# A change to a kernel

A Trainium2 kernel in Tile for eight cores. Each change is traced through the code before it is run; then its result is given, and at the end why.

## The inputs

From the reference program:

~~~python
kernel_name = 'mk_prb_d1_jaxref_r2_e63069'
_drawn_inputs = setup_float32
def setup_float32(seed: int=0):
    np.random.seed(seed)
    _w = jnp.asarray
    def _L0_attn_setup():
        import jax, jax.numpy as jnp
        import numpy as np
        B, N, DM, H = (1, 1024, 512, 16)
        CURV = 1.0
        key = jax.random.key(0)
        ks = jax.random.split(key, 5)
        s = 1.0 / np.sqrt(DM)
        x = jax.random.normal(ks[0], (B, N, DM), dtype=jnp.float32)
        Wq = jax.random.uniform(ks[1], (DM, DM), jnp.float32, -s, s)
        Wk = jax.random.uniform(ks[2], (DM, DM), jnp.float32, -s, s)
        Wv = jax.random.uniform(ks[3], (DM, DM), jnp.float32, -s, s)
        Wo = jax.random.uniform(ks[4], (DM, DM), jnp.float32, -s, s)
        return {'x': x, 'Wq': Wq, 'Wk': Wk, 'Wv': Wv, 'Wo': Wo}
    _L0_attn_in = _L0_attn_setup()
    def _L0_ffn_setup():
        import jax, jax.numpy as jnp
        import numpy as np
        INT4_QMAX = 7.0
        def simulate_quantize_int4(w):
            scale = jnp.max(jnp.abs(w)) / INT4_QMAX
            q = jnp.clip(jnp.round(w / scale), -8.0, 7.0)
            return q * scale
        key = jax.random.key(0)
        k_x, k_w, k_bias, k_a, k_b = jax.random.split(key, 5)
        d_in, features, rank = (512, 512, 16)
        x = jax.random.normal(k_x, (4, 4096, d_in), dtype=jnp.float32)
        kernel = jax.random.normal(k_w, (d_in, features), dtype=jnp.float32)
        bias = jax.random.normal(k_bias, (features,), dtype=jnp.float32)
        a = jax.random.normal(k_a, (d_in, rank), dtype=jnp.float32) * (1.0 / np.sqrt(d_in))
        b = jax.random.normal(k_b, (rank, features), dtype=jnp.float32) * 0.01
        return {'x': x, 'kernel': kernel, 'bias': bias, 'a': a, 'b': b}
    _L0_ffn_in = _L0_ffn_setup()
    _d = {'L0_attn_x': _L0_attn_in['x'], 'L0_attn_Wq': _L0_attn_in['Wq'], 'L0_attn_Wk': _L0_attn_in['Wk'], 'L0_attn_Wv': _L0_attn_in['Wv'], 'L0_attn_Wo': _L0_attn_in['Wo'], 'L0_ffn_kernel': _L0_ffn_in['kernel'], 'L0_ffn_bias': _L0_ffn_in['bias'], 'L0_ffn_a': _L0_ffn_in['a'], 'L0_ffn_b': _L0_ffn_in['b']}
    _x0 = _d['L0_attn_x']
    _d['L0_attn_x'] = jax.random.normal(jax.random.fold_in(jax.random.key(0), 1), (8, 1024, 512), dtype=_x0.dtype)
    del _x0
    return _d
def setup_float32(seed=0):
    import zlib
    import numpy as np
    out = dict(_drawn_inputs(seed))
    spreads = {}
    factors = {'L0_attn_Wq': 8.0,
     'L0_attn_Wk': 8.0,
     'L0_attn_Wv': 8.0,
     'L0_attn_Wo': 8.0,
     'L0_ffn_a': 8.0,
     'L0_ffn_b': 8.0}
    for name, (base, spread) in spreads.items():
        noise = np.random.default_rng([zlib.crc32(name.encode()), seed]).standard_normal(out[name].shape)
        drawn = base * np.exp(spread * noise) if base else spread * noise
        out[name] = jnp.asarray(drawn.astype(out[name].dtype))
    for name, factor in factors.items():
        out[name] = (out[name] * factor).astype(out[name].dtype)
    return out
def setup_inputs():
    return {k: jnp.asarray(v).astype(jnp.bfloat16) for k, v in setup_float32(0).items()}
~~~

## The kernel

This version passes the check below.

~~~python
from contextlib import ExitStack
import concourse.bass as bass
import concourse.tile as tile
from concourse import mybir
from concourse.libnrt import PhysicalAddress, get_dma_mask_from_physical, logical_to_physical_core_id
from concourse.masks import make_identity
A = mybir.ActivationFunctionType
ALU = mybir.AluOpType
AX = mybir.AxisListType
F32 = mybir.dt.float32
BF = mybir.dt.bfloat16
ET = mybir.EngineType
NT = 8
H = 16
HD = 32
EPS = 1e-5
CHUNKS = [(0, 512), (512, 256), (768, 128), (896, 128)]
def input_shard_spec():
    return {"L0_attn_x": (("core_a", "core_b", "hbm"), None, None)}
def chip_peer_phys(arm, rank):
    base = arm.logical - arm.logical % 8
    return logical_to_physical_core_id(base + rank, arm.node_id_4)
def kernel(tc, ins, outs):
    nc = tc.nc
    x_in = ins["L0_attn_x"]
    out = outs[0]
    pe, dve, act, pool = nc.tensor, nc.vector, nc.scalar, nc.gpsimd
    with tc.sbuf_pool(name="const", bufs=1) as cp, \
         tc.sbuf_pool(name="work", bufs=2) as wp, \
         tc.sbuf_pool(name="att", bufs=4) as ap_, \
         tc.psum_pool(name="ps", bufs=2) as sp, \
         tc.psum_pool(name="po", bufs=1) as pp:
        act.preload_act_table(A.Sqrt)
        def stile(dtype, name):
            n = 1024 if dtype == F32 else 2048
            return sp.tile([128, n], dtype, name=name, tag="S")
        def mtile(dtype, name):
            return pp.tile([128, 512 if dtype == F32 else 1024], dtype, name=name, tag="M", bufs=3)
        idt = cp.tile([128, 128], BF, name="idt")
        make_identity(nc, idt[:])
        epst = cp.tile([128, 1], F32, name="epst")
        dve.memset(epst[:], EPS)
        m1 = cp.tile([128, 1], F32, name="m1")
        dve.memset(m1[:], -1.0)
        x_sb = cp.tile([128, NT, 512], BF, name="x_sb")
        xv = x_in[0].rearrange("(t p) d -> p t d", p=128)
        w0 = cp.tile([128, 3, 512], BF, name="w0")
        w_sb = {}
        def load_x(t):
            nc.sync.dma_start(out=x_sb[:, t:t + 2, :], in_=xv[:, t:t + 2, :])
        load_x(0)
        for i, nm in enumerate(("q", "k", "v")):
            nc.sync.dma_start(out=w0[:, i, :], in_=ins[f"L0_attn_W{nm}"][0:128, :])
        for t in range(2, NT, 2):
            load_x(t)
        for nm, tg in (("q", "r"), ("k", "z"), ("v", "z2")):
            w_sb[nm] = cp.tile([128, 3, 512], BF, name=f"w{nm}")
            nc.sync.dma_start(out=w_sb[nm][:],
                              in_=ins[f"L0_attn_W{nm}"][128:512, :].rearrange("(t p) d -> p t d", p=128))
        w_sb["o"] = wp.tile([128, 4, 512], BF, name="wo", tag="OT", bufs=1)
        nc.sync.dma_start(out=w_sb["o"][:], in_=ins["L0_attn_Wo"].rearrange("(t p) d -> p t d", p=128))
        kws = []
        for i in range(2):
            kws.append(wp.tile([128, 1024], BF, name=f"kw{i}", tag="ob"))
            nc.sync.dma_start(out=kws[i][:].rearrange("p (t d) -> p t d", t=2),
                              in_=ins["L0_ffn_kernel"][256 * i:256 * i + 256, :].rearrange("(t p) d -> p t d", p=128))
        la = cp.tile([128, 4, 16], BF, name="la")
        nc.sync.dma_start(out=la[:], in_=ins["L0_ffn_a"].rearrange("(t p) r -> p t r", p=128))
        lb = cp.tile([16, 512], BF, name="lb")
        nc.sync.dma_start(out=lb[:], in_=ins["L0_ffn_b"][:, :])
        biasr = cp.tile([128, 512], BF, name="biasr")
        dve.memset(biasr[:], 0.0)
        nc.sync.dma_start(out=biasr[0:1, :], in_=ins["L0_ffn_bias"].rearrange("(o f) -> o f", o=1))
        feat2 = [cp.tile([128, NT, 2, 4, 64], BF, name=f"feat{i}") for i in range(2)]
        vneg = cp.tile([128, NT, H, 33], BF, name="vneg")
        mblk = cp.tile([128, 8, 2, 66], BF, name="mblk")
        ones = cp.tile([128, 128], BF, name="ones")
        ones0 = cp.tile([128, 128], BF, name="ones0")
        def fill_feat(f):
            pool.memset(f[:, :, :, :, 38:63], 0.0)
            pool.memset(f[:, :, 0, :, 32:34], 1.0)
            pool.memset(f[:, :, 1, :, 34:36], 1.0)
            pool.memset(f[:, :, :, :, 63:64], 1.0)
        def fill_rest():
            pool.memset(vneg[:, :, :, 32:33], -1.0)
            pool.memset(mblk[:], 0.0)
            fill_feat(feat2[1])
            pool.memset(ones[:], 1.0)
            pool.memset(ones0[:], 0.0)
            pool.memset(ones0[0:1, :], 1.0)
        fill_feat(feat2[0])
        WT = cp.tile([128, 4, 4, 384], BF, name="WT")
        WoT = cp.tile([128, 4, 512], BF, name="WoT")
        def wtrans0():
            pt = stile(BF, "ptw")
            for i in range(3):
                for kt in range(4):
                    pe.transpose(pt[:, (kt * 3 + i) * 128:(kt * 3 + i + 1) * 128],
                                 w0[:, i, kt * 128:(kt + 1) * 128], idt[:])
            yield
            act.copy(WT[:, :, 0, :], pt[:, 0:1536].rearrange("p (k c) -> p k c", k=4))
            yield
        def wtrans(hq):
            for k2 in (0, 2):
                pt = mtile(BF, "ptw")
                for i, nm in enumerate(("q", "k", "v")):
                    for k in range(2):
                        pe.transpose(pt[:, (k * 3 + i) * 128:(k * 3 + i + 1) * 128],
                                     w_sb[nm][:, hq - 1, (k2 + k) * 128:(k2 + k + 1) * 128], idt[:])
                yield
                dve.tensor_copy(WT[:, k2:k2 + 2, hq, :], pt[:, 0:768].rearrange("p (k c) -> p k c", k=2))
        xnT = cp.tile([128, 4, 1024], BF, name="xnT")
        mvs, xns = {}, {}
        def ln_stats(t2):
            mv = mvs[t2] = cp.tile([128, 2, 2], F32, name=f"mv{t2}")
            for t in range(t2, t2 + 2):
                st = wp.tile([128, 6], F32, name="st")
                dve.bn_stats(st[:], x_sb[:, t, :])
                dve.bn_aggr(mv[:, t - t2, :], st[:])
            act.activation(mv[:, :, 1], mv[:, :, 1], A.Sqrt, bias=epst[:])
        def ln_norm(t2):
            mv = mvs[t2]
            xn = xns[t2] = wp.tile([128, 2, 512], BF, name="xn", tag="xs", bufs=4)
            rs = wp.tile([128, 2], F32, name="rs")
            dve.reciprocal(rs[:], mv[:, :, 1])
            nm_ = wp.tile([128, 2], F32, name="nm_")
            dve.scalar_tensor_tensor(nm_[:], mv[:, :, 0], -1.0, rs[:], ALU.mult, ALU.mult)
            for t in range(2):
                (dve, pool)[t].tensor_scalar(xn[:, t, :], x_sb[:, t2 + t, :], rs[:, t:t + 1], nm_[:, t:t + 1],
                                             ALU.mult, ALU.add)
        def xn_transpose(t2):
            xn = xns[t2]
            pt = mtile(BF, "pt")
            for kt in range(4):
                for t in range(2):
                    pe.transpose(pt[:, (kt * 2 + t) * 128:(kt * 2 + t + 1) * 128],
                                 xn[:, t, kt * 128:(kt + 1) * 128], idt[:])
            yield
            (dve.tensor_copy if t2 == 6 else act.copy)(
                xnT[:, :, t2 * 128:(t2 + 2) * 128], pt[:].rearrange("p (k t) -> p k t", k=4))
            yield
        QK = [cp.tile([128, 2, 1024], BF, name=f"QK{i}") for i in range(8)]
        qk_sb = [cp.tile([128, NT, 8, 32], BF, name=f"qk{i}") for i in range(2)]
        n2all = cp.tile([128, 4, NT, 8], F32, name="n2all")
        def feature_mm(hq, t2):
            ps = stile(F32, "pqkv")
            for t in range(2):
                for kt in range(4):
                    pe.matmul(ps[:, t * 512:t * 512 + 384], xnT[:, kt, (t2 + t) * 128:(t2 + t + 1) * 128],
                              WT[:, kt, hq, :], start=(kt == 0), stop=(kt == 3))
            yield
            pv = ps[:].rearrange("p (t c) -> p t c", t=2)
            sl = slice(t2, t2 + 2)
            act.copy(qk_sb[hq % 2][:, sl].rearrange("p t h d -> p t (h d)"), pv[:, :, 0:256])
            act.activation(vneg[:, sl, hq * 4:hq * 4 + 4, 0:32],
                           pv[:, :, 256:384].rearrange("p t (h d) -> p t h d", d=32), A.Copy, scale=-1.0)
            yield
        def feature_mm1(hq, t):
            ps = mtile(F32, "pqkv")
            for kt in range(4):
                pe.matmul(ps[:, 0:384], xnT[:, kt, t * 128:(t + 1) * 128],
                          WT[:, kt, hq, :], start=(kt == 0), stop=(kt == 3))
            yield
            act.copy(qk_sb[hq % 2][:, t].rearrange("p h d -> p (h d)"), ps[:, 0:256])
            act.activation(vneg[:, t, hq * 4:hq * 4 + 4, 0:32],
                           ps[:, 256:384].rearrange("p (h d) -> p h d", d=32), A.Copy, scale=-1.0)
        def feature_vec(hq, t0, n):
            f = feat2[hq % 2]
            sl = slice(t0, t0 + n)
            qk = qk_sb[hq % 2][:, sl]
            sq = wp.tile([128, 4, 8, 32], BF, name="sq", tag="xs", bufs=4)
            dve.tensor_tensor(sq[:, 0:n], qk, qk, ALU.mult)
            n2 = n2all[:, hq, sl, :]
            dve.tensor_reduce(n2, sq[:, 0:n], AX.X, ALU.add)
            am = wp.tile([128, 4, 8], F32, name="am")
            dve.tensor_scalar(am[:, 0:n, 0:4], n2[:, :, 0:4], 0.5, -0.5, ALU.mult, ALU.add)
            dve.tensor_scalar(am[:, 0:n, 4:8], n2[:, :, 4:8], -0.5, 0.5, ALU.mult, ALU.add)
            al = wp.tile([128, 4, 8], F32, name="al")
            dve.reciprocal(al[:, 0:n], am[:, 0:n])
            hl = wp.tile([128, 4, 8, 2], BF, name="hl")
            dve.tensor_copy(hl[:, 0:n, :, 0], al[:, 0:n])
            dve.tensor_tensor(hl[:, 0:n, :, 1], al[:, 0:n], hl[:, 0:n, :, 0], ALU.subtract)
            for a in range(2):
                (dve if a and hq == 0 else pool).tensor_tensor(
                    f[:, sl, a, :, 0:32], qk[:, :, 4 * a:4 * a + 4, :],
                    al[:, 0:n, 4 * a:4 * a + 4].unsqueeze(3).to_broadcast([128, n, 4, 32]), ALU.mult)
            pool.tensor_copy(f[:, sl, 0, :, 34:36], hl[:, 0:n, 0:4, :])
            pool.tensor_copy(f[:, sl, 0, :, 36:38], hl[:, 0:n, 0:4, :])
            pool.tensor_scalar(f[:, sl, 1, :, 32:34], hl[:, 0:n, 4:8, :], -1.0, 0.0, ALU.mult, ALU.add)
            pool.tensor_scalar(f[:, sl, 1, :, 36:38], hl[:, 0:n, 4:8, 0:1].to_broadcast([128, n, 4, 2]),
                               -1.0, 0.0, ALU.mult, ALU.add)
        def feature_pair(hq, hp):
            f = feat2[hq % 2]
            g = hq * 2 + hp
            q = QK[g]
            for a in (1, 0):
                pt = mtile(BF, "ptf")
                for t in range(NT):
                    pe.transpose(pt[:, t * 128:(t + 1) * 128], f[:, t, a, 2 * hp:2 * hp + 2, :], idt[:])
                yield
                (act.copy if g == 0 and a == 0 else dve.tensor_copy)(q[:, a, :], pt[:])
            pm = mtile(F32, "pm")
            for t in range(NT):
                pe.matmul(pm[:, 0:66], f[:, t, 1, 2 * hp:2 * hp + 2, :], vneg[:, t, 2 * g:2 * g + 2, :],
                          start=(t == 0), stop=(t == NT - 1))
            yield
            for s in range(2):
                r0, c0 = 64 * s, 33 * s
                act.activation(mblk[r0:r0 + 64, g, 0, c0:c0 + 33], pm[r0:r0 + 64, c0:c0 + 33], A.Copy, scale=-1.0)
                dve.scalar_tensor_tensor(mblk[r0:r0 + 64, g, 1, c0:c0 + 33], pm[r0:r0 + 64, c0:c0 + 33], -1.0,
                                         mblk[r0:r0 + 64, g, 0, c0:c0 + 33], ALU.mult, ALU.subtract)
            ready.add(g)
        ready = set()
        def feature_pair0():
            f, q = feat2[0], QK[0]
            pts = [mtile(BF, "ptf") for a in range(2)]
            pm = mtile(F32, "pm")
            for t0 in (0, 4):
                for a in (1, 0):
                    for t in range(t0, t0 + 4):
                        pe.transpose(pts[a][:, t * 128:(t + 1) * 128], f[:, t, a, 0:2, :], idt[:])
            for t in range(NT):
                pe.matmul(pm[:, 0:66], f[:, t, 1, 0:2, :], vneg[:, t, 0:2, :], start=(t == 0), stop=(t == NT - 1))
            dve.tensor_copy(q[:, 1, :], pts[1][:])
            act.copy(q[:, 0, :], pts[0][:])
            mblk_fill(0, pm)
            ready.add(0)
        def mblk_fill(g, pm):
            for s in range(2):
                r0, c0 = 64 * s, 33 * s
                act.activation(mblk[r0:r0 + 64, g, 0, c0:c0 + 33], pm[r0:r0 + 64, c0:c0 + 33], A.Copy, scale=-1.0)
                dve.scalar_tensor_tensor(mblk[r0:r0 + 64, g, 1, c0:c0 + 33], pm[r0:r0 + 64, c0:c0 + 33], -1.0,
                                         mblk[r0:r0 + 64, g, 0, c0:c0 + 33], ALU.mult, ALU.subtract)
        Weff = cp.tile([128, 4, 512], BF, name="Weff")
        aT = cp.tile([16, 512], BF, name="aT")
        def sc(nm):
            return cp.tile([128, 1], F32, name=nm)
        s0, e0, e1, s_, e2, e3, fl, Fm, rc, r7, mx, gm = (sc(f"sc{i}") for i in range(12))
        mx2 = cp.tile([128, 2], F32, name="mx2")
        def ffn_prep0():
            for k2 in (0, 2):
                pt = mtile(BF, "ptwo")
                for k in range(2):
                    for ot in range(4):
                        pe.transpose(pt[:, (k * 4 + ot) * 128:(k * 4 + ot + 1) * 128],
                                     w_sb["o"][:, ot, (k2 + k) * 128:(k2 + k + 1) * 128], idt[:])
                yield
                dve.tensor_copy(WoT[:, k2:k2 + 2, :], pt[:].rearrange("p (k o) -> p k o", k=2))
        def quant():
            for i in range(2):
                dve.tensor_reduce(mx2[:, i:i + 1], kws[i][:], AX.X, ALU.max, apply_absolute_value=True)
            dve.tensor_reduce(mx[:], mx2[:], AX.X, ALU.max)
            yield
            dg = wp.tile([128, 128], BF, name="dg")
            dve.tensor_scalar(dg[:], idt[:], mx[:], None, ALU.mult)
            pm = mtile(F32, "pmx")
            pe.matmul(pm[:, 0:128], ones[:], dg[:], start=True, stop=True)
            yield
            dve.tensor_reduce(gm[:], pm[:, 0:128], AX.X, ALU.max)
            dve.tensor_scalar(s0[:], gm[:], 1.0 / 7.0, None, ALU.mult)
            dve.tensor_scalar(e0[:], s0[:], 8.0, gm[:], ALU.mult, ALU.subtract)
            dve.tensor_tensor(e1[:], e0[:], s0[:], ALU.subtract)
            dve.scalar_tensor_tensor(s_[:], e1[:], -1.0 / 7.0, s0[:], ALU.mult, ALU.add)
            dve.tensor_scalar(e2[:], s_[:], 8.0, gm[:], ALU.mult, ALU.subtract)
            dve.tensor_tensor(e3[:], e2[:], s_[:], ALU.subtract)
            dve.tensor_scalar(fl[:], e3[:], 3.5 * 2.0 ** 23, gm[:], ALU.mult, ALU.is_gt)
            dve.tensor_scalar(Fm[:], fl[:], -(2.0 ** -18), 1.0, ALU.mult, ALU.add)
            dve.reciprocal(rc[:], gm[:])
            dve.tensor_scalar(r7[:], rc[:], 7.0, None, ALU.mult)
            yield
            MG = 1.5 * 2.0 ** 23
            for kw in kws:
                t1 = ap_.tile([128, 1024], F32, name="t1", tag="z2")
                pool.tensor_scalar(t1[:], kw[:], r7[:], 384.0, ALU.mult, ALU.add)
                pool.tensor_scalar(t1[:], t1[:], -384.0, Fm[:], ALU.add, ALU.mult)
                yield
                dve.tensor_scalar(kw[:], t1[:], MG, MG, ALU.add, ALU.subtract)
                dve.tensor_scalar(kw[:], kw[:], 7.0, -8.0, ALU.min, ALU.max)
                yield
        def ffn_prep1():
            pa = mtile(BF, "pa")
            for kt in range(4):
                pe.transpose(pa[0:16, kt * 128:(kt + 1) * 128], la[:, kt, :], idt[:])
            yield
            dve.tensor_copy(aT[:], pa[0:16, 0:512])
        def ffn_prep2(kt):
            pl = mtile(F32, "pl")
            pe.matmul(pl[:, 0:512], aT[:, kt * 128:(kt + 1) * 128], lb[:], start=True, stop=True)
            yield
            dve.scalar_tensor_tensor(Weff[:, kt, :], kws[kt // 2][:, kt % 2 * 512:(kt % 2 + 1) * 512], s_[:], pl[:, 0:512], ALU.mult, ALU.add)
        class Unit:
            pass
        class Frac:
            def __init__(self):
                self.a = 0.0
            def __call__(self, x):
                self.a += x
                if self.a >= 1.0:
                    self.a -= 1.0
                    return True
                return False
        fA, fP = Frac(), Frac()
        units = []
        order = [(ci, g) for h0 in (0, 2) for ci in range(2) for g in range(h0, h0 + 2)]
        order += [(0, g) for g in range(4, 8)] + [(1, g) for g in range(4, 8)]
        order += [(ci, g) for ci in range(2, len(CHUNKS)) for g in range(8)]
        for ci, g in order:
            c0, cw = CHUNKS[ci]
            js = 512 // cw
            if True:
                for jp in range(4 // js):
                    u = Unit()
                    u.ci, u.g, u.jp, u.c0, u.cw, u.js, u.itc = ci, g, jp, c0, cw, js, cw // 128
                    u.first, u.last = jp == 0, jp == 4 // js - 1
                    u.n = len(units)
                    u.A = fA(0.4)
                    u.P = not u.A and fP(0.2)
                    units.append(u)
        Obs = {}
        def S(u, jj):
            q = QK[u.g]
            if jj == 0:
                if u.A:
                    u.c2 = ap_.tile([128, 2, 1024], F32, name="c2", bufs=2)
                else:
                    u.z = ap_.tile([128, 2, 1024], BF, name="z", tag="zr", bufs=7)
                    u.z2 = ap_.tile([128, 2, 1024], BF, name="z2")
            def mm(o_ap, j, s):
                jt = (u.jp * 2 + jj) * u.js + j
                rows = slice(64 * s, 64 * s + (64 if u.A else 63))
                pe.matmul(o_ap, q[rows, 1, jt * 128:(jt + 1) * 128],
                          q[rows, 0, u.c0:u.c0 + u.cw], start=True, stop=True,
                          skip_group_check=True)
            if u.A:
                pm = [mtile(F32, "sa") for s in range(2)]
                for j in range(u.js):
                    for s in range(2):
                        mm(pm[s][:, j * u.cw:(j + 1) * u.cw], j, s)
                for s in range(2):
                    act.activation(u.c2[:, jj, s * 512:(s + 1) * 512], pm[s][:], A.Square)
            else:
                ps = stile(F32, "sc")
                for j in range(u.js):
                    for s in range(2):
                        mm(ps[:, s * 512 + j * u.cw:s * 512 + (j + 1) * u.cw], j, s)
                dve.tensor_scalar(u.z[:, jj, :], ps[:], 0.0, None, ALU.max)
                pool.tensor_scalar(u.z2[:, jj, :], u.z[:, jj, :], 2.0, 1.0, ALU.add, ALU.mult)
        def mulz(u):
            if not u.A:
                if u.P:
                    for jj in range(2):
                        pool.tensor_tensor(u.z[:, jj], u.z[:, jj], u.z2[:, jj], ALU.mult)
                else:
                    dve.tensor_tensor(u.z[:], u.z[:], u.z2[:], ALU.mult)
        def sqrt(u):
            if u.A:
                u.z = ap_.tile([128, 2, 1024], BF, name="r", tag="zr", bufs=7)
                rf = u.z[:].rearrange("p a c -> p (a c)")
                act.activation(rf, u.c2[:].rearrange("p a c -> p (a c)"), A.Sqrt, bias=m1[:])
                dve.tensor_scalar(rf, rf, 0.0, None, ALU.max)
            else:
                rf = u.z[:].rearrange("p a c -> p (a c)")
                act.activation(rf, rf, A.Sqrt)
            u.r = u.z[:].rearrange("p a (s j c) -> p a s j c", s=2, j=u.js)
        def PV(u):
            g, itc = u.g, u.itc
            if u.first:
                if u.ci not in Obs:
                    Obs[u.ci] = wp.tile([128, 4, 512], BF, name="Ob", tag="Ob")
                PV.po = pp.tile([128, 4, 66], F32, name="po", tag="O")
                for i in range(itc * 2):
                    it, hl = i // 2, i % 2
                    pe.matmul(PV.po[:, it, :], QK[g][:, 0, u.c0 + it * 128:u.c0 + (it + 1) * 128],
                              mblk[:, g, hl, :], start=(i == 0), stop=False, skip_group_check=True)
            po = PV.po
            for jj in range(2):
                for j in range(u.js):
                    jt = (u.jp * 2 + jj) * u.js + j
                    for s in range(2):
                        for it in range(itc):
                            pe.matmul(po[:, it, 33 * s:33 * s + 33], u.r[:, jj, s, j, it * 128:(it + 1) * 128],
                                      vneg[:, jt, 2 * g + s, :], start=False,
                                      stop=(jt == 7 and s == 1 and it == itc - 1), skip_group_check=True)
            if u.last:
                Ob = Obs[u.ci]
                rec = wp.tile([128, 4, 2], F32, name="rec")
                pov = po[:, 0:itc, :].rearrange("p i (s e) -> p i s e", s=2)
                dve.reciprocal(rec[:, 0:itc, :], pov[:, :, :, 32])
                dve.tensor_tensor(Ob[:, 0:itc, g * 64:g * 64 + 64].rearrange("p i (s d) -> p i s d", s=2),
                                  pov[:, :, :, 0:32],
                                  rec[:, 0:itc, :].unsqueeze(3).to_broadcast([128, itc, 2, 32]), ALU.mult)
                if g == 7:
                    side.append(out_stage(u.ci, Ob))
        def send(si, t0, n, ob):
            rows = slice(t0 * 128, (t0 + n) * 128)
            for arm in tc.SwitchCoreId([ET.Pool, ET.SP], n=256):
                rank = arm.logical % 8
                root = PhysicalAddress.from_phys(chip_peer_phys(arm, 0), node_id=arm.node_id_4)
                if rank:
                    mask = get_dma_mask_from_physical(arm.pa.phys, root.phys)
                    cc.remote_dma(lands[si][rank - 1].rearrange("(t p) d -> p t d", p=128), ob[:, 0:n, :],
                                  remote_sem=cc.sems[si], pid=root.pnc,
                                  routing_id=root.rid, dma_engine_mask=mask)
                else:
                    nc.sync.dma_start(out=out[0, rows, :].rearrange("(t p) d -> p t d", p=128),
                                      in_=ob[:, 0:n, :])
                    todo = ([sends[si - 1]] if si else []) + ([(si, rows)] if si == NS - 1 else [])
                    for sj, rj in todo:
                        inc = sum(bin(get_dma_mask_from_physical(chip_peer_phys(arm, r), root.phys)).count("1")
                                  for r in range(1, 8))
                        cc.wait_inc(cc.sems[sj], inc, acquire=[lands[sj][:]])
                        for b in range(1, 8):
                            nc.sync.dma_start(out=out[b, rj, :], in_=lands[sj][b - 1])
            sends.append((si, rows))
        def out_stage(ci, Ob):
            c0, cw = CHUNKS[ci]
            itc = cw // 128
            pend = []
            OT = wp.tile([128, 4, 4, 128], BF, name="OT", tag="OT", bufs=1)
            for it in range(itc):
                t = c0 // 128 + it
                pt = mtile(BF, "pto")
                for kt in range(4):
                    pe.transpose(pt[:, kt * 128:(kt + 1) * 128], Ob[:, it, kt * 128:(kt + 1) * 128], idt[:])
                yield
                dve.tensor_copy(OT[:, it], pt[:, 0:512].rearrange("p (k t) -> p k t", k=4))
                if it % 2 == 0:
                    ob = wp.tile([128, 2, 512], BF, name="ob", tag="ob")
                pf = mtile(F32, "pf")
                for kt in range(4):
                    pe.matmul(pf[:], xnT[:, kt, t * 128:(t + 1) * 128], Weff[:, kt, :], start=(kt == 0), stop=False)
                pe.matmul(pf[:], ones0[:], biasr[:], start=False, stop=False)
                pe.matmul(pf[:], idt[:], x_sb[:, t, :], start=False, stop=False)
                for kt in range(4):
                    pe.matmul(pf[:], OT[:, it, kt, :], WoT[:, kt, :], start=False, stop=(kt == 3))
                yield
                act.copy(ob[:, it % 2, :], pf[:])
                if it % 2 or it == itc - 1:
                    pend.append((t - it % 2, it % 2 + 1, ob))
            for _ in range(6 if c0 + cw < NT * 128 else 0):
                yield
            for p in pend:
                send(len(sends), *p)
        NS = sum((cw // 128 + 1) // 2 for _, cw in CHUNKS)
        sends = []
        lands = []
        for c0, cw in CHUNKS:
            for i2 in range(0, cw // 128, 2):
                n = min(2, cw // 128 - i2)
                lands.append(nc.dram_tensor(f"land{len(lands)}", [7, n * 128, 512], BF))
        stack = ExitStack()
        cc = stack.enter_context(tc.collective(replica_groups=[list(range(8))],
                                               shared_outs=[l[:] for l in lands], sems=NS))
        cc.wait_entry_barrier(synchronizes=[l[:] for l in lands])
        prologue = tc.manual_schedule(engines={ET.PE, ET.Activation, ET.DVE, ET.Pool})
        prologue.__enter__()
        ln_stats(0)
        wt0 = wtrans0()
        next(wt0)
        ln_stats(2)
        ln_norm(0)
        next(wt0)
        T, M = {}, {}
        def go(d, fn, *args):
            k = args[-1]
            if k not in d:
                d[k] = fn(*args)
            next(d[k])
        go(T, xn_transpose, 0)
        ln_stats(4)
        ln_norm(2)
        go(T, xn_transpose, 0)
        go(T, xn_transpose, 2)
        ln_stats(6)
        ln_norm(4)
        go(M, feature_mm, 0, 0)
        go(T, xn_transpose, 2)
        go(T, xn_transpose, 4)
        ln_norm(6)
        go(M, feature_mm, 0, 0)
        go(T, xn_transpose, 4)
        go(M, feature_mm, 0, 2)
        go(T, xn_transpose, 6)
        go(M, feature_mm, 0, 2)
        go(T, xn_transpose, 6)
        go(M, feature_mm, 0, 4)
        feature_vec(0, 0, 4)
        go(M, feature_mm, 0, 4)
        go(M, feature_mm, 0, 6)
        go(M, feature_mm, 0, 6)
        feature_vec(0, 4, 4)
        fill_rest()
        feature_pair0()
        prologue.__exit__(None, None, None)
        def once(fn, *args):
            fn(*args)
            yield
        side = [feature_pair(0, 1)]
        for hq in range(1, 4):
            side.append(wtrans(hq))
            for t4 in (0, 4):
                side += [feature_mm1(hq, t) for t in range(t4, t4 + 4)]
                side.append(once(feature_vec, hq, t4, 4))
            side += [feature_pair(hq, hp) for hp in range(2)]
        side += [ffn_prep0(), quant(), ffn_prep1()] + [ffn_prep2(kt) for kt in range(4)]
        def step(n=1):
            for _ in range(n):
                while side:
                    if next(side[0], side) is side:
                        side.pop(0)
                    else:
                        break
        N = len(units)
        def at(n):
            return units[n] if 0 <= n < N else None
        for n in range(N + 5):
            u, p1_, p2_, p3_, p4_, p5_ = (at(n - i) for i in range(6))
            f = at(n + 3)
            while f and f.g not in ready:
                step()
            if 3 not in ready:
                step()
            if u:
                S(u, 0)
                S(u, 1)
            step()
            if p1_ and not p1_.P:
                mulz(p1_)
            if p2_ and p2_.P:
                mulz(p2_)
            if p4_ and p4_.P:
                sqrt(p4_)
            if p3_ and not p3_.P:
                sqrt(p3_)
            step()
            if p5_:
                PV(p5_)
        while side:
            step()
        stack.close()
~~~

## The check

Each version is built for the chip and then run in the instruction-level simulator with its race detector on. The run must end, and the outputs must be finite and agree with the reference within bounds. A version can fail by a data race, a semaphore race, a deadlock, NaN or inf, wrong values, a read of memory that it has not written, or a refusal by the build. The simulator fills memory that was never written with NaN and refuses most reads of bytes that still belong to an earlier tile. Tile gives a tile its slot at its first write; tiles of one tag take their slots in the order in which the code first writes them, while other ready work may be reordered; a deadlock over slots is found when the kernel is built.

## Change 1, to the kernel above

~~~diff
--- before.py
+++ after.py
@@ -14,6 +14,7 @@
 H = 16
 HD = 32
 EPS = 1e-5
+NMIN = 6.0
 CHUNKS = [(0, 512), (512, 256), (768, 128), (896, 128)]
 def input_shard_spec():
     return {"L0_attn_x": (("core_a", "core_b", "hbm"), None, None)}
@@ -53,9 +54,10 @@
             nc.sync.dma_start(out=w0[:, i, :], in_=ins[f"L0_attn_W{nm}"][0:128, :])
         for t in range(2, NT, 2):
             load_x(t)
-        for nm, tg in (("q", "r"), ("k", "z"), ("v", "z2")):
-            w_sb[nm] = cp.tile([128, 3, 512], BF, name=f"w{nm}")
-            nc.sync.dma_start(out=w_sb[nm][:],
+        wall = cp.tile([128, 9, 512], BF, name="wall")
+        for i, nm in enumerate(("q", "k", "v")):
+            w_sb[nm] = wall[:, 3 * i:3 * i + 3, :]
+            nc.sync.dma_start(out=w_sb[nm],
                               in_=ins[f"L0_attn_W{nm}"][128:512, :].rearrange("(t p) d -> p t d", p=128))
         w_sb["o"] = wp.tile([128, 4, 512], BF, name="wo", tag="OT", bufs=1)
         nc.sync.dma_start(out=w_sb["o"][:], in_=ins["L0_attn_Wo"].rearrange("(t p) d -> p t d", p=128))
@@ -71,7 +73,7 @@
         biasr = cp.tile([128, 512], BF, name="biasr")
         dve.memset(biasr[:], 0.0)
         nc.sync.dma_start(out=biasr[0:1, :], in_=ins["L0_ffn_bias"].rearrange("(o f) -> o f", o=1))
-        feat2 = [cp.tile([128, NT, 2, 4, 64], BF, name=f"feat{i}") for i in range(2)]
+        feat = cp.tile([128, NT, 2, 4, 64], BF, name="feat")
         vneg = cp.tile([128, NT, H, 33], BF, name="vneg")
         mblk = cp.tile([128, 8, 2, 66], BF, name="mblk")
         ones = cp.tile([128, 128], BF, name="ones")
@@ -84,11 +86,10 @@
         def fill_rest():
             pool.memset(vneg[:, :, :, 32:33], -1.0)
             pool.memset(mblk[:], 0.0)
-            fill_feat(feat2[1])
             pool.memset(ones[:], 1.0)
             pool.memset(ones0[:], 0.0)
             pool.memset(ones0[0:1, :], 1.0)
-        fill_feat(feat2[0])
+        fill_feat(feat)
         WT = cp.tile([128, 4, 4, 384], BF, name="WT")
         WoT = cp.tile([128, 4, 512], BF, name="WoT")
         def wtrans0():
@@ -140,7 +141,7 @@
                 xnT[:, :, t2 * 128:(t2 + 2) * 128], pt[:].rearrange("p (k t) -> p k t", k=4))
             yield
         QK = [cp.tile([128, 2, 1024], BF, name=f"QK{i}") for i in range(8)]
-        qk_sb = [cp.tile([128, NT, 8, 32], BF, name=f"qk{i}") for i in range(2)]
+        qk_sb = cp.tile([128, NT, 8, 32], BF, name="qk")
         n2all = cp.tile([128, 4, NT, 8], F32, name="n2all")
         def feature_mm(hq, t2):
             ps = stile(F32, "pqkv")
@@ -151,7 +152,7 @@
             yield
             pv = ps[:].rearrange("p (t c) -> p t c", t=2)
             sl = slice(t2, t2 + 2)
-            act.copy(qk_sb[hq % 2][:, sl].rearrange("p t h d -> p t (h d)"), pv[:, :, 0:256])
+            act.copy(qk_sb[:, sl].rearrange("p t h d -> p t (h d)"), pv[:, :, 0:256])
             act.activation(vneg[:, sl, hq * 4:hq * 4 + 4, 0:32],
                            pv[:, :, 256:384].rearrange("p t (h d) -> p t h d", d=32), A.Copy, scale=-1.0)
             yield
@@ -161,13 +162,13 @@
                 pe.matmul(ps[:, 0:384], xnT[:, kt, t * 128:(t + 1) * 128],
                           WT[:, kt, hq, :], start=(kt == 0), stop=(kt == 3))
             yield
-            act.copy(qk_sb[hq % 2][:, t].rearrange("p h d -> p (h d)"), ps[:, 0:256])
+            act.copy(qk_sb[:, t].rearrange("p h d -> p (h d)"), ps[:, 0:256])
             act.activation(vneg[:, t, hq * 4:hq * 4 + 4, 0:32],
                            ps[:, 256:384].rearrange("p (h d) -> p h d", d=32), A.Copy, scale=-1.0)
         def feature_vec(hq, t0, n):
-            f = feat2[hq % 2]
+            f = feat
             sl = slice(t0, t0 + n)
-            qk = qk_sb[hq % 2][:, sl]
+            qk = qk_sb[:, sl]
             sq = wp.tile([128, 4, 8, 32], BF, name="sq", tag="xs", bufs=4)
             dve.tensor_tensor(sq[:, 0:n], qk, qk, ALU.mult)
             n2 = n2all[:, hq, sl, :]
@@ -190,7 +191,7 @@
             pool.tensor_scalar(f[:, sl, 1, :, 36:38], hl[:, 0:n, 4:8, 0:1].to_broadcast([128, n, 4, 2]),
                                -1.0, 0.0, ALU.mult, ALU.add)
         def feature_pair(hq, hp):
-            f = feat2[hq % 2]
+            f = feat
             g = hq * 2 + hp
             q = QK[g]
             for a in (1, 0):
@@ -212,7 +213,7 @@
             ready.add(g)
         ready = set()
         def feature_pair0():
-            f, q = feat2[0], QK[0]
+            f, q = feat, QK[0]
             pts = [mtile(BF, "ptf") for a in range(2)]
             pm = mtile(F32, "pm")
             for t0 in (0, 4):
@@ -316,7 +317,7 @@
                     u.A = fA(0.4)
                     u.P = not u.A and fP(0.2)
                     units.append(u)
-        Obs = {}
+        Obs = [cp.tile([128, 2, cw // 128, 512], BF, name=f"Ob{ci}") for ci, (_, cw) in enumerate(CHUNKS)]
         def S(u, jj):
             q = QK[u.g]
             if jj == 0:
@@ -365,8 +366,6 @@
         def PV(u):
             g, itc = u.g, u.itc
             if u.first:
-                if u.ci not in Obs:
-                    Obs[u.ci] = wp.tile([128, 4, 512], BF, name="Ob", tag="Ob")
                 PV.po = pp.tile([128, 4, 66], F32, name="po", tag="O")
                 for i in range(itc * 2):
                     it, hl = i // 2, i % 2
@@ -386,11 +385,94 @@
                 rec = wp.tile([128, 4, 2], F32, name="rec")
                 pov = po[:, 0:itc, :].rearrange("p i (s e) -> p i s e", s=2)
                 dve.reciprocal(rec[:, 0:itc, :], pov[:, :, :, 32])
-                dve.tensor_tensor(Ob[:, 0:itc, g * 64:g * 64 + 64].rearrange("p i (s d) -> p i s d", s=2),
+                dve.tensor_tensor(Ob[:, 0, 0:itc, g * 64:g * 64 + 64].rearrange("p i (s d) -> p i s d", s=2),
                                   pov[:, :, :, 0:32],
                                   rec[:, 0:itc, :].unsqueeze(3).to_broadcast([128, itc, 2, 32]), ALU.mult)
                 if g == 7:
+                    if u.ci == 0:
+                        side.append(fallback())
                     side.append(out_stage(u.ci, Ob))
+        sel = []
+        mn = cp.tile([128, 1], F32, name="mn")
+        viol = cp.tile([128, 1], BF, name="viol")
+        flag = cp.tile([128, 1], mybir.dt.int32, name="flag")
+        def fallback():
+            dve.tensor_reduce(mn[:], n2all[:].rearrange("p a t h -> p (a t h)"), AX.X, ALU.min)
+            dve.tensor_scalar(viol[:], mn[:], NMIN, None, ALU.is_lt)
+            yield
+            pm = mtile(F32, "pv")
+            pe.matmul(pm[:, 0:1], ones[:], viol[:], start=True, stop=True)
+            yield
+            dve.tensor_scalar(flag[:], pm[:, 0:1], 0.0, None, ALU.is_gt)
+            yield
+            reg = nc.values_load(flag[0:1, 0:1], engines=[ET.PE, ET.Activation, ET.DVE], min_val=0, max_val=1)
+            sel.append(reg)
+            with tc.If(reg > 0):
+                exact_attention()
+        xsm = cp.tile([128, 40], F32, name="xsm")
+        NCH = [(ci, i) for ci, (_, cw) in enumerate(CHUNKS) for i in range(cw // 128)]
+        def exact_attention():
+            wf = wall[:].rearrange("p a b -> p (a b)").bitcast(F32)
+            KS, w = wf[0:64, 0:1024], wf[:, 1024:2048]
+            LQ, SQ = wf[0:64, 2048:2176], wf[0:32, 2176:2304]
+            w0f = w0[:].rearrange("p a b -> p (a b)")
+            den, e, eT = w0f[:, 0:1024].bitcast(F32), w0f[:, 0:1024], w0f[:, 1024:1536]
+            nq, nq1, dmin, rec, onec = (xsm[:, i:i + 1] for i in range(5))
+            acc = xsm[:, 7:40]
+            pb = mtile(F32, "xps")
+            pbb = pb[:].bitcast(BF)
+            dve.memset(onec, 1.0)
+            dve.memset(LQ[32:64, :], 1.0)
+            halves = [slice(0, 512), slice(512, 1024)]
+            for h in range(H):
+                hq, hh = divmod(h, 4)
+                for c in halves:
+                    for o in (0, 32):
+                        for kt in range(4):
+                            pe.matmul(pb[o:o + 32, :], WT[:, kt, hq, 128 + hh * 32:160 + hh * 32], xnT[:, kt, c],
+                                      start=(kt == 0), stop=(kt == 3), skip_group_check=True)
+                    act.copy(KS[0:32, c], pb[0:32, :])
+                    act.activation(KS[32:64, c], pb[32:64, :], A.Square)
+                for it in range(NT):
+                    cols = slice(it * 128, (it + 1) * 128)
+                    for kt in range(4):
+                        pe.matmul(pb[0:32, 0:128], WT[:, kt, hq, hh * 32:hh * 32 + 32], xnT[:, kt, cols],
+                                  start=(kt == 0), stop=(kt == 3))
+                    act.mul(LQ[0:32, :], pb[0:32, 0:128], -2.0)
+                    act.activation(SQ, pb[0:32, 0:128], A.Square)
+                    pe.matmul(pb[:, 0:1], SQ, onec[0:32, :], start=True, stop=True)
+                    dve.tensor_copy(nq, pb[:, 0:1])
+                    dve.tensor_scalar(nq1, nq, -1.0, 1.0, ALU.mult, ALU.add)
+                    for c in halves:
+                        pe.matmul(pb[:], LQ[32:64, :], KS[32:64, c], start=True, stop=True)
+                        dve.tensor_scalar(den, pb[:], -1.0, 1.0, ALU.mult, ALU.add)
+                        dve.tensor_scalar(den, den, nq1, 1e-6, ALU.mult, ALU.max)
+                        dve.reciprocal(den, den)
+                        pe.matmul(pb[:], LQ, KS[:, c], start=True, stop=True)
+                        dve.tensor_scalar(w[:, c], pb[:], nq, 0.0, ALU.add, ALU.max)
+                        dve.tensor_tensor(w[:, c], w[:, c], den, ALU.mult)
+                        dve.tensor_scalar(w[:, c], w[:, c], 2.0, 0.0, ALU.mult, ALU.max)
+                        dve.scalar_tensor_tensor(den, w[:, c], 2.0, w[:, c], ALU.add, ALU.mult)
+                        act.activation(den, den, A.Sqrt)
+                        dve.tensor_tensor(w[:, c], w[:, c], den, ALU.add)
+                    act.activation(w, w, A.Ln, bias=onec)
+                    dve.tensor_reduce(dmin, w, AX.X, ALU.min)
+                    act.activation(e, w, A.Exp, bias=dmin, scale=-1.0)
+                    for c in range(2):
+                        for j in range(4):
+                            pe.transpose(pbb[:, j * 128:(j + 1) * 128], e[:, (c * 4 + j) * 128:(c * 4 + j + 1) * 128],
+                                         idt[:])
+                        dve.tensor_copy(eT, pbb[:, 0:512])
+                        for j in range(4):
+                            pe.matmul(pb[:, 400:433], eT[:, j * 128:(j + 1) * 128],
+                                      vneg[:, c * 4 + j, h, :], start=(j == 0), stop=(j == 3))
+                        if c == 0:
+                            dve.tensor_copy(acc, pb[:, 400:433])
+                        else:
+                            dve.tensor_tensor(acc, acc, pb[:, 400:433], ALU.add)
+                    dve.reciprocal(rec, acc[:, 32:33])
+                    ci, i = NCH[it]
+                    dve.tensor_scalar(Obs[ci][:, 1, i, h * 32:(h + 1) * 32], acc[:, 0:32], rec, None, ALU.mult)
         def send(si, t0, n, ob):
             rows = slice(t0 * 128, (t0 + n) * 128)
             for arm in tc.SwitchCoreId([ET.Pool, ET.SP], n=256):
@@ -421,7 +503,9 @@
                 t = c0 // 128 + it
                 pt = mtile(BF, "pto")
                 for kt in range(4):
-                    pe.transpose(pt[:, kt * 128:(kt + 1) * 128], Ob[:, it, kt * 128:(kt + 1) * 128], idt[:])
+                    pe.transpose(pt[:, kt * 128:(kt + 1) * 128],
+                                 Ob[:, bass.ds(sel[0], 1), it, kt * 128:(kt + 1) * 128].rearrange("p a c -> p (a c)"),
+                                 idt[:])
                 yield
                 dve.tensor_copy(OT[:, it], pt[:, 0:512].rearrange("p (k t) -> p k t", k=4))
                 if it % 2 == 0:
~~~

### Trace

1. The diff, hunk by hunk.
 - `NMIN = 6.0`: a threshold.
 - `wq`, `wk`, `wv` become slices of one `wall` [128,9,512] BF. `w_sb[nm]` is now an access pattern rather than a tile.
 - `feat2` (two tiles) becomes one `feat`. `fill_rest` loses the second fill.
 - `qk_sb` (two tiles) becomes one. `feature_mm`, `feature_mm1`, `feature_vec`, `feature_pair` and `feature_pair0` follow.
 - `Obs` changes from a dict of work tiles (tag "Ob", two slots) to four const tiles [128,2,cw//128,512]. PV writes index 0.
 - New: `fallback`, `sel`, `mn`, `viol`, `flag`, `xsm` and `exact_attention`, the last inside `tc.If(reg > 0)` with one "M" tile `pb`.
 - `out_stage` reads `Ob[:, bass.ds(sel[0], 1), it, ...]`.

2. `wall`. The three loads write rows 0:3, 3:6 and 6:9 of dim 1, which are disjoint. `wtrans(hq)` reads `w_sb[nm][:, hq - 1, ...]` with hq 1..3, so indices 0..2 within each slice, as before. `w_sb["o"]` is still a tile and keeps `[:]`. The names and bytes agree.

3. Does the single `feat` mix head groups? `side` is consumed from the front: `feature_pair(0,1)`, then `wtrans(1)`, four `feature_mm1(1,·)`, `feature_vec(1,0,4)`, four more, `feature_vec(1,4,4)`, then both `feature_pair(1,·)`. So group 1's writes to `feat` are traced after group 0's last transpose and `pm` matmul, and group 2's come after `feature_pair(1,1)`. These are dependencies on one tile, traced in the right order, so they become waits. The constant columns (a=0: 32:34, a=1: 34:36, 63, zeros 38:63) are not rewritten by `feature_vec`, which writes 0:32, 34:38 for a=0 and 0:34, 36:38 for a=1. They survive from `fill_feat(feat)`. The lost overlap costs only time.

4. Single `qk_sb`. `feature_mm1(1,0)` overwrites t=0 after `feature_vec(0,0,4)` has been traced in the prologue. Middle trip: `feature_mm1(2,4)` follows `feature_vec(1,4,4)`. Its readers are DVE (`sq`, and the a=1 multiply of group 0) and Pool, and the ACT write waits for both. The last trip, hq=3, is the same.

5. Space. Removed per partition: `feat` 8·2·4·64·2 = 8192, `qk` 8·8·32·2 = 4096, two "Ob" slots 2·4096 = 8192, total 20480. Added: Obs 8192+4096+2048+2048 = 16384, plus `xsm` 160 and three tiny tiles. The total falls.

6. When does `fallback` run, and is `n2all` complete? It is appended when ci=0, g=7 ends. Unit g=7 needed 7 in `ready`, so all four hq have passed `feature_vec`, and every one of the 4·8·8 columns of `n2all` is written. `order` has (0,7) ahead of every (1,4..7), so chunk 0 is the first to reach g=7. `fallback` is appended just before `out_stage(0)` and pops only after `sel.append(reg)`. The first `sel[0]` evaluation follows it. Later chunks also find `sel` filled.

7. What is the flag on these inputs? Normalised x has about unit variance. W is uniform in ±8/√512, variance 64/(3·512), so q has variance about 512·64/1536 = 21.3. The squared norm over 32 components averages about 683. The minimum over about 262144 values (8 cores, 1024 rows, 32 q/k heads) lies near the 1e-6 tail, in the low hundreds, far above 6. So `viol` is 0, the ones-matmul gives 0, `flag` is int32 0, and the branch is not taken on any core.

8. Operands of `fallback`. `pe.matmul(pm[:, 0:1], ones[:], viol[:])` is BF with BF into FP32 PSUM. `ones` is filled in `fill_rest`. DVE reads one PSUM input and writes SBUF. `values_load` reads `flag[0:1,0:1]`, int32, on PE, Activation and DVE. `exact_attention` uses only `pe`, `act` and `dve`, so no Pool or SP instruction needs that condition. The dynamic read is a PE transpose, and PE holds the register. The engine sets match.

9. Does a not-taken branch leave an unwritten read? With reg=0, `bass.ds(0,1)` selects half 0. PV writes `Ob[:, 0, 0:itc, g*64...]` for g=0..7, i.e. all 512 columns. Half 1 stays unwritten but is not addressed. `xsm` is used only inside the branch. For Obs[2] and Obs[3] the first write in code order is inside the If. They are const tiles with their own names and one slot each, so no earlier tile need give up that slot. Builder handling of a tile first written in a conditional is not printed; the static slot gives no failure by itself.

10. The branch is still built, so its operands must be legal. `wf` has 4608/2 = 2304 FP32 columns: KS 0:1024, w 1024:2048, LQ 2048:2176, SQ 2176:2304, which fits exactly. `w0f` has 1536: `den` is 512 FP32 over 0:1024, `e` takes the same bytes after `den` is finished, `eT` is 1024:1536. `xsm` is 40 wide: scalars 0..4, `acc` 7:40 = 33. The FP32 matmuls pair FP32 with FP32 (LQ/KS, SQ/onec), and the BF matmuls pair BF (WT/xnT, eT/vneg). Contractions at rows 32:64 match for `LQ[32:64]` and `KS[32:64]`. Outputs at PSUM partitions 0 or 32 satisfy the Trainium skill's TensorE page, which ties the column tile to the output's start at 0/32/64/96. Transposes write BF into `pbb`, the input dtype, in even unit-step runs. Output `pb[:, 400:433]` lies inside one bank. No DVE instruction takes two PSUM tensors: `acc + pb` has one. The tensor_tensor SBUF inputs start at partition 0.

11. Is PSUM or "M" slot order blocked? `pb` takes one of three "M" slots. `pm` of `fallback` ends at `flag`. The two "sa" tiles of each `S` call are consumed within it by ACT. No generator ahead in `side` holds an "M" tile, because `side` is serial. The open `po` is in tag "O", a different bank, so `pb`'s `start` flags cannot clear its bits; the skill's PSUM page confines the clear to the bank written. No slot cycle appears.

12. Does `out_stage` keep its operand shape? `Ob[:, ds, it, slice]` is [128,1,128]. Merging (a c) with a=1 gives [128,128], step 1. For chunk 3 (itc=1) the half stride is 512 elements, and reg 0 stays in bounds; reg 1 would too, given `max_val=1`. The merge keeps the register-held offset.

13. Activation tables. The branch adds Ln and Exp, but the table loads are placed per block by the compiler back end according to the skill's activation-table page, so Sqrt after the join gets its own load where needed. The untaken branch leaves Sqrt active.

14. Weighing. No fault follows from the printed code. The riskiest new access is the register-indexed read of `Obs`, half of which is never written on these inputs. It closes by `flag` = 0 and PV's `Ob[:, 0, ...]` writes. The remaining doubt is the builder's treatment of the conditional, chiefly a refusal over the If or the dynamic transpose operand. The forecast is a pass.

Verdict before the run: it passes the check (chance of passing: 69 in 100).

### Result

The version passed the check.

## Why change 1 passed

A near version deadlocked:

~~~text
concourse.bass_interp.DeadlockException: Deadlock detected!
Tile onesf_2603 (needed by I-2602, BassTileConditionalBlock from kernel.py::409) is waiting for a slot of tag 'zr' of pool 'att' (bufs=7); only 2 of that tag's slots are held (by z_2527, z_2571), but this control-flow block can't start until as many are free as its body uses.
Tile po_9099 (needed by I-9100, InstMatmult from kernel.py::371) is waiting for a slot of tag 'O' of pool 'po' (bufs=1); all of that tag's slots are held by po_8992.
If the tiles on a line above must be live at the same time, raise bufs= for their tag or give some of them another tag.
[cut]
~~~

From that version to this one:

~~~diff
--- before.py
+++ after.py
@@ -55,7 +55,8 @@
         for t in range(2, NT, 2):
             load_x(t)
-        for nm, tg in (("q", "r"), ("k", "z"), ("v", "z2")):
-            w_sb[nm] = cp.tile([128, 3, 512], BF, name=f"w{nm}")
-            nc.sync.dma_start(out=w_sb[nm][:],
+        wall = cp.tile([128, 9, 512], BF, name="wall")
+        for i, nm in enumerate(("q", "k", "v")):
+            w_sb[nm] = wall[:, 3 * i:3 * i + 3, :]
+            nc.sync.dma_start(out=w_sb[nm],
                               in_=ins[f"L0_attn_W{nm}"][128:512, :].rearrange("(t p) d -> p t d", p=128))
         w_sb["o"] = wp.tile([128, 4, 512], BF, name="wo", tag="OT", bufs=1)
@@ -409,72 +410,68 @@
             with tc.If(reg > 0):
                 exact_attention()
+        xsm = cp.tile([128, 40], F32, name="xsm")
+        NCH = [(ci, i) for ci, (_, cw) in enumerate(CHUNKS) for i in range(cw // 128)]
         def exact_attention():
-            onesf = ap_.tile([32, 128], F32, name="onesf", tag="zr", bufs=7)
-            dve.memset(onesf[:], 1.0)
-            onec = ap_.tile([128, 1], F32, name="onec", tag="zr", bufs=7)
-            dve.memset(onec[:], 1.0)
+            wf = wall[:].rearrange("p a b -> p (a b)").bitcast(F32)
+            KS, w = wf[0:64, 0:1024], wf[:, 1024:2048]
+            LQ, SQ = wf[0:64, 2048:2176], wf[0:32, 2176:2304]
+            w0f = w0[:].rearrange("p a b -> p (a b)")
+            den, e, eT = w0f[:, 0:1024].bitcast(F32), w0f[:, 0:1024], w0f[:, 1024:1536]
+            nq, nq1, dmin, rec, onec = (xsm[:, i:i + 1] for i in range(5))
+            acc = xsm[:, 7:40]
+            pb = mtile(F32, "xps")
+            pbb = pb[:].bitcast(BF)
+            dve.memset(onec, 1.0)
+            dve.memset(LQ[32:64, :], 1.0)
+            halves = [slice(0, 512), slice(512, 1024)]
             for h in range(H):
                 hq, hh = divmod(h, 4)
-                mats = []
-                for a in range(2):
-                    ps = stile(F32, "xq")
-                    for half in range(2):
+                for c in halves:
+                    for o in (0, 32):
                         for kt in range(4):
-                            pe.matmul(ps[0:32, half * 512:(half + 1) * 512],
-                                      WT[:, kt, hq, a * 128 + hh * 32:a * 128 + hh * 32 + 32],
-                                      xnT[:, kt, half * 512:(half + 1) * 512], start=(kt == 0), stop=(kt == 3))
-                    m_ = ap_.tile([32, 1024], F32, name="xm", tag="zr", bufs=7)
-                    act.mul(m_[:], ps[0:32, :], 1.0 if a else -2.0)
-                    sq = ap_.tile([32, 1024], F32, name="xs", tag="zr", bufs=7)
-                    act.activation(sq[:], ps[0:32, :], A.Square)
-                    mats.append((m_, sq))
-                (qm, sqq), (km, sqk) = mats
-                nkp = stile(F32, "xk")
-                for half in range(2):
-                    pe.matmul(nkp[:, half * 512:(half + 1) * 512], onesf[:], sqk[:, half * 512:(half + 1) * 512],
-                              start=True, stop=True)
-                nk1 = ap_.tile([128, 1024], F32, name="nk1", tag="zr", bufs=7)
-                dve.tensor_scalar(nk1[:], nkp[:], -1.0, 1.0, ALU.mult, ALU.add)
-                nqp = mtile(F32, "xn2")
+                            pe.matmul(pb[o:o + 32, :], WT[:, kt, hq, 128 + hh * 32:160 + hh * 32], xnT[:, kt, c],
+                                      start=(kt == 0), stop=(kt == 3), skip_group_check=True)
+                    act.copy(KS[0:32, c], pb[0:32, :])
+                    act.activation(KS[32:64, c], pb[32:64, :], A.Square)
                 for it in range(NT):
-                    pe.matmul(nqp[:, it:it + 1], sqq[:, it * 128:(it + 1) * 128], onesf[:, 0:1], start=True, stop=True)
-                nq = wp.tile([128, 2, 8], F32, name="xnq")
-                dve.tensor_copy(nq[:, 0, :], nqp[:, 0:8])
-                dve.tensor_scalar(nq[:, 1, :], nqp[:, 0:8], -1.0, 1.0, ALU.mult, ALU.add)
-                for ci, (c0, cw) in enumerate(CHUNKS):
-                    for i in range(cw // 128):
-                        it = c0 // 128 + i
-                        ps = stile(F32, "xg")
-                        for half in range(2):
-                            c = slice(half * 512, (half + 1) * 512)
-                            pe.matmul(ps[:, c], qm[:, it * 128:(it + 1) * 128], km[:, c], start=True, stop=False)
-                            pe.matmul(ps[:, c], onesf[:], sqk[:, c], start=False, stop=True)
-                        w = ap_.tile([128, 1024], F32, name="xw", tag="z2")
-                        den = ap_.tile([128, 1024], F32, name="xd", tag="z2")
-                        dve.tensor_scalar(w[:], ps[:], nq[:, 0, it:it + 1], 0.0, ALU.add, ALU.max)
-                        dve.tensor_scalar(den[:], nk1[:], nq[:, 1, it:it + 1], 1e-6, ALU.mult, ALU.max)
-                        dve.reciprocal(den[:], den[:])
-                        dve.tensor_tensor(w[:], w[:], den[:], ALU.mult)
-                        dve.tensor_scalar(w[:], w[:], 2.0, 0.0, ALU.mult, ALU.max)
-                        dve.scalar_tensor_tensor(den[:], w[:], 2.0, w[:], ALU.add, ALU.mult)
-                        act.activation(den[:], den[:], A.Sqrt)
-                        dve.tensor_tensor(w[:], w[:], den[:], ALU.add)
-                        act.activation(w[:], w[:], A.Ln, bias=onec[:])
-                        dmin = wp.tile([128, 1], F32, name="dmin")
-                        dve.tensor_reduce(dmin[:], w[:], AX.X, ALU.min)
-                        e = ap_.tile([128, 1024], BF, name="xe", tag="z2")
-                        act.activation(e[:], w[:], A.Exp, bias=dmin[:], scale=-1.0)
-                        pt = stile(BF, "xt")
-                        for jt in range(NT):
-                            pe.transpose(pt[:, jt * 128:(jt + 1) * 128], e[:, jt * 128:(jt + 1) * 128], idt[:])
-                        eT = ap_.tile([128, 1024], BF, name="xeT", tag="z2")
-                        dve.tensor_copy(eT[:], pt[:, 0:1024])
-                        po = mtile(F32, "xo")
-                        for jt in range(NT):
-                            pe.matmul(po[:, 0:33], eT[:, jt * 128:(jt + 1) * 128], vneg[:, jt, h, :],
-                                      start=(jt == 0), stop=(jt == NT - 1))
-                        rec = wp.tile([128, 1], F32, name="xrec")
-                        dve.reciprocal(rec[:], po[:, 32:33])
-                        dve.tensor_scalar(Obs[ci][:, 1, i, h * 32:(h + 1) * 32], po[:, 0:32], rec[:], None, ALU.mult)
+                    cols = slice(it * 128, (it + 1) * 128)
+                    for kt in range(4):
+                        pe.matmul(pb[0:32, 0:128], WT[:, kt, hq, hh * 32:hh * 32 + 32], xnT[:, kt, cols],
+                                  start=(kt == 0), stop=(kt == 3))
+                    act.mul(LQ[0:32, :], pb[0:32, 0:128], -2.0)
+                    act.activation(SQ, pb[0:32, 0:128], A.Square)
+                    pe.matmul(pb[:, 0:1], SQ, onec[0:32, :], start=True, stop=True)
+                    dve.tensor_copy(nq, pb[:, 0:1])
+                    dve.tensor_scalar(nq1, nq, -1.0, 1.0, ALU.mult, ALU.add)
+                    for c in halves:
+                        pe.matmul(pb[:], LQ[32:64, :], KS[32:64, c], start=True, stop=True)
+                        dve.tensor_scalar(den, pb[:], -1.0, 1.0, ALU.mult, ALU.add)
+                        dve.tensor_scalar(den, den, nq1, 1e-6, ALU.mult, ALU.max)
+                        dve.reciprocal(den, den)
+                        pe.matmul(pb[:], LQ, KS[:, c], start=True, stop=True)
+                        dve.tensor_scalar(w[:, c], pb[:], nq, 0.0, ALU.add, ALU.max)
+                        dve.tensor_tensor(w[:, c], w[:, c], den, ALU.mult)
+                        dve.tensor_scalar(w[:, c], w[:, c], 2.0, 0.0, ALU.mult, ALU.max)
+                        dve.scalar_tensor_tensor(den, w[:, c], 2.0, w[:, c], ALU.add, ALU.mult)
+                        act.activation(den, den, A.Sqrt)
+                        dve.tensor_tensor(w[:, c], w[:, c], den, ALU.add)
+                    act.activation(w, w, A.Ln, bias=onec)
+                    dve.tensor_reduce(dmin, w, AX.X, ALU.min)
+                    act.activation(e, w, A.Exp, bias=dmin, scale=-1.0)
+                    for c in range(2):
+                        for j in range(4):
+                            pe.transpose(pbb[:, j * 128:(j + 1) * 128], e[:, (c * 4 + j) * 128:(c * 4 + j + 1) * 128],
+                                         idt[:])
+                        dve.tensor_copy(eT, pbb[:, 0:512])
+                        for j in range(4):
+                            pe.matmul(pb[:, 400:433], eT[:, j * 128:(j + 1) * 128],
+                                      vneg[:, c * 4 + j, h, :], start=(j == 0), stop=(j == 3))
+                        if c == 0:
+                            dve.tensor_copy(acc, pb[:, 400:433])
+                        else:
+                            dve.tensor_tensor(acc, acc, pb[:, 400:433], ALU.add)
+                    dve.reciprocal(rec, acc[:, 32:33])
+                    ci, i = NCH[it]
+                    dve.tensor_scalar(Obs[ci][:, 1, i, h * 32:(h + 1) * 32], acc[:, 0:32], rec, None, ALU.mult)
         def send(si, t0, n, ob):
             rows = slice(t0 * 128, (t0 + n) * 128)
~~~

The easiest place to break was slot space for the conditional body. The message states the rule: a control-flow block "can't start until as many are free as its body uses".

In the near version the body first wrote `onesf`, `onec`, then per head two `xm`, two `xs` and `nk1`, all under tag 'zr'. That is seven different names or instances for one head, against `bufs=7`. The message shows two slots held by `z_2527` and `z_2571`. Units still in flight own such tiles: `S` runs five loop trips ahead of `PV`, so their last readers come later in the code. The second line of the message shows that later work stopped as well, at `po_9099`, with `po_8992` holding the only 'O' slot. Likely `po_8992` is kept by an `u.A` unit whose `r`, also of tag 'zr', is first written by `sqrt` after the block in the code and so queues behind it. That unit's `PV` cannot run, so neither the 'O' slot nor the `z` tiles of the units after it come free. The message does not name that `r`.

Now the scratch is `wall[:]...bitcast(F32)`, `w0` and `xsm`, all const storage; the weights in `wall` and `w0` were transposed earlier. The only tile that the body takes from a shared tag is `pb = mtile(F32, "xps")`, one of three 'M' slots. `sa`, `ptw`, `pm` and other 'M' tiles are read without help from anything after the block, so a slot comes free. The taken branch was not run if, as step 7 computes, the flag is 0.

On a chip. No chip run of this version is shown, and a pass in the simulator leaves that open.

The trace in hindsight. The forecast was right. Step 11 decided it: it found that the body takes one 'M' slot and that no 'M' tile is held across the block. It did not state that the block needs its slots free before it starts, nor look at 'zr', so the real risk is closed only in part. Step 14 ranked the register-indexed `Obs` read as the riskiest access; the near version's message points to slots. The recounts hold: 20480 bytes removed, 16384 added for `Obs`, 2304 FP32 columns in `wf`. Step 9 left open how the builder treats a tile first written in the conditional; the pass settles that, and the doubt over the dynamic transpose operand, for build and simulator. The branch's arithmetic stays not run.

To carry over. When a conditional block is added to a pipelined Tile kernel, count the slots its body needs per tag and compare them with the slots that in-flight tiles, released only by later code, still hold. Scratch kept in finished const tiles needs no such slots.
